# A change to a kernel

A Trainium2 kernel in raw Bass. Each change is traced through the code before it is run; then its result is given, and at the end why.

## The inputs

The reference program's inputs, by name, type and shape:

~~~text
x: float32 [2, 1024, 256]
cond_1024: float32 [2, 256]
L0_attn_Wq: float32 [256, 256]
L0_attn_Wk: float32 [256, 256]
L0_attn_Wv: float32 [256, 256]
L0_attn_conv_q: float32 [256, 4]
L0_attn_conv_k: float32 [256, 4]
L0_attn_conv_v: float32 [256, 4]
L0_attn_Wb: float32 [256, 4]
L0_attn_fir_s: float32 [256, 3]
L0_attn_fir_m: float32 [256, 15]
L0_attn_fir_l: float32 [256, 64]
L0_attn_gW1: float32 [5376, 512]
L0_attn_gb1: float32 [512]
L0_attn_gW2: float32 [512, 20]
L0_attn_gb2: float32 [20]
L0_attn_log_tau: float32 [4]
L0_attn_eps_logit: float32 [4, 5]
L0_attn_norm_w: float32 [64]
L0_attn_Wo: float32 [256, 256]
L0_cond2_W: float32 [256, 512]
L0_cond2_b: float32 [256]
L0_cond2_alpha: float32 [256]
L0_ffn_gate_w: float32 [8, 256]
L0_ffn_gate_b: float32 [8]
L0_ffn_w1: float32 [8, 1024, 256]
L0_ffn_b1: float32 [8, 1024]
L0_ffn_w2: float32 [8, 256, 1024]
L0_ffn_b2: float32 [8, 256]
~~~

## The kernel

This version passes the check below. Parts that the changes do not touch are left out, as marked.

~~~python
from collections import namedtuple
from contextlib import ExitStack
import numpy as np
import concourse.bass as bass
from concourse import mybir
F32 = mybir.dt.float32
ALU = mybir.AluOpType
ACT = mybir.ActivationFunctionType
AX = mybir.AxisListType
P = 128
B, T, D = 2, 1024, 256
C = D // P
J = C * B
H, DV = 4, 64
NP = 5
NS = 4
SUB = 4
# ... lines 18 to 22 left out
CH = 64
CHUNKS = T // CH
HF = 512
E, EH = 8, 1024
N = 512
# ... lines 28 to 30 left out
EARLY = 3
# ... lines 32 to 34 left out
def load_and_spike(nc, d, m):
# ... lines 36 to 38 left out
    UNITS = PARTS * J
    RING = J
    HALF = float(1.5 * 2 ** 23)
    I16 = mybir.dt.int16
    with ExitStack() as own:
        sb = lambda n, s, t=F32: own.enter_context(nc.sbuf_tensor("spike_" + n, s, t))
        sem = lambda n: m.early.enter_context(nc.semaphore("spike_" + n))
# ... lines 46 to 66 left out
        CHUNKS = W_TILES // W_CHUNK
# ... lines 68 to 76 left out
        w_in = [sem(f"gate_w_in{i}") for i in range(2)]
# ... lines 78 to 102 left out
        def _(act):
            act.wait_ge(edge_set, 2 * RING + 3)
            act.wait_ge(x_in, 5 * 16)
            def slope(u):
                if u >= 2:
                    act.wait_ge(summed, u - 1)
                nc.scalar.activation(rate4[u % 2][:], x_of(u), ACT.Relu, scale=float(SUB * DT)).then_inc(rated4, 1)
# ... lines 110 to 116 left out
            def first_count(u):
# ... lines 118 to 121 left out
                nc.scalar.activation(count[i][:, 2:].rearrange("p (t s) -> p s t", s=SUB), line[u % 2][:], ACT.Relu,
                                     bias=mid[:]).then_inc(rounded, 1)
# ... lines 124 to 159 left out
        def _(pe):
            pe.wait_ge(x_in, 5 * 16)
            for ch in range(CHUNKS):
                pe.wait_ge(w_in[ch % 2], 16 * (ch // 2 + 1))
                for i in range(W_CHUNK):
                    pair, a = divmod(ch * W_CHUNK + i, NS // 2)
                    at = P - 64 * a - pair
# ... lines 167 to 172 left out
        def _(dve):
# ... lines 174 to 177 left out
            def lines(u):
# ... lines 179 to 184 left out
                nc.vector.tensor_scalar(rate1[i][:], x_of(u), 0.0, DT, ALU.max, ALU.mult).then_inc(rated, 1)
# ... lines 186 to 238 left out
            with dve.If(wrong > 0):
                nc.vector.tensor_copy(v, v0[:]).then_inc(exact, 1)
                with dve.Fori(0, T) as t:
                    for k in range(SUB):
                        at = t * (6 * SUB + 1) + (6 * k + 1)
                        dve.wait_ge(exact, at)
                        nc.vector.scalar_tensor_tensor(u, m.xT[:, :, bass.ds(t, 1)].rearrange("p j o -> p (j o)"),
                                                       0.0, v, ALU.max, ALU.bypass).then_inc(exact, 1)
                        dve.wait_ge(exact, at + 1)
                        nc.vector.scalar_tensor_tensor(u, u, DT, v, ALU.mult, ALU.add).then_inc(exact, 1)
                        dve.wait_ge(exact, at + 2)
                        nc.vector.tensor_scalar(n, u, HALF, HALF, ALU.add, ALU.subtract).then_inc(exact, 1)
                        dve.wait_ge(exact, at + 3)
                        nc.vector.tensor_tensor(more, n, u, ALU.is_gt).then_inc(exact, 1)
                        dve.wait_ge(exact, at + 4)
                        nc.vector.tensor_tensor(s, n, more, ALU.subtract).then_inc(exact, 1)
                        dve.wait_ge(exact, at + 5)
                        nc.vector.tensor_tensor(v, u, s, ALU.subtract).then_inc(exact, 1)
                    nc.vector.tensor_scalar(m.hs[:, :, bass.ds(t, 1)].rearrange("p j o -> p (j o)"), s, PER_DT, None,
                                            ALU.mult).then_inc(exact, 1)
            dve.wait_ge(joined, 4)
def project(nc, d, m):
    with ExitStack() as own:
        sb = lambda n, s: own.enter_context(nc.sbuf_tensor("proj_" + n, s, F32))
        sem = lambda n: m.middle.enter_context(nc.semaphore("proj_" + n))
# ... lines 264 to 285 left out
        UNITS = [(i, j) for i in range(3) for j in range(J)]
# ... lines 287 to 293 left out
        def _(sp):
            for x in m.done_with:
                sp.sem_clear(x)
            for i, (a, cw) in enumerate(((d.Wq, d.conv_q), (d.Wk, d.conv_k), (d.Wv, d.conv_v))):
                sp.dma_start(w[:, i], a.rearrange("(c p) n -> p c n", p=P)).then_inc(w_in, 16)
                sp.dma_start(wc[:, i], cw.rearrange("(c p) n -> p c n", p=P)).then_inc(w_in, 16)
            sp.dma_start(wb4[:], d.Wb.rearrange("(c p) n -> p c n", p=P)).then_inc(w_in, 16)
            sp.dma_start(pick[:], d.c_pick).then_inc(w_in, 16)
            sp.dma_start(spread, d.c_spread).then_inc(w_in, 16)
        @block.tensor
        def _(pe):
            pe.wait_ge(w_in, 9 * 16)
# ... lines 306 to 341 left out
        def _(act):
# ... lines 343 to 351 left out
            for u in range(len(UNITS)):
# ... lines 353 to 358 left out
                if u == LAG + NORMED:
                    act.wait_ge(sum_ready, NORMED)
                    nc.scalar.activation(nrm[:], ps[0:ROWS, :], ACT.Sqrt, bias=m.eps6[0:ROWS, :]).then_inc(root_ready, 1)
# ... lines 362 to 364 left out
            for e in range(2):
                for half in range(2):
                    to = m.beta[e * DV:(e + 1) * DV].rearrange("p (i h) (c b) -> p i h c b", h=2, b=B)
                    nc.scalar.activation(to[:, :, half], by_head[half * DV:(half + 1) * DV, :, :, :, e],
                                         ACT.Sigmoid).then_inc(beta_ready, 1)
# ... lines 370 to 372 left out
        def _(dve):
            dve.wait_ge(w_in, 9 * 16)
            dve.wait_ge(padded, 1)
            for u, (i, j) in enumerate(UNITS):
# ... lines 377 to 381 left out
                nc.vector.tensor_scalar(out, pre[:, u % 2, 0:T], wc[:, i, c, 0:1], None, ALU.mult).then_inc(conv_step, 1)
                for k in range(1, KQ):
                    dve.wait_ge(conv_step, (KQ - 1) * u + k)
                    nc.vector.scalar_tensor_tensor(out, pre[:, u % 2, k:k + T], wc[:, i, c, k:k + 1], out,
                                                   ALU.mult, ALU.add).then_inc(conv_step if k < KQ - 1 else conv_ready, 1)
# ... lines 387 to 389 left out
            for g in range(GROUPS):
# ... lines 391 to 394 left out
                nc.vector.tensor_tensor(x, x, pb[g % 2][:], ALU.mult).then_inc(unit_ready, 1)
            dve.wait_ge(unit_ready, GROUPS)
def fir(nc, d, m):
# ... lines 398 to 403 left out
    RING = 3
    S_TAPS = FIR[0]
    with ExitStack() as own:
        sb = lambda n, s: own.enter_context(nc.sbuf_tensor("fir_" + n, s, F32))
        sem = lambda n: m.middle.enter_context(nc.semaphore("fir_" + n))
# ... lines 409 to 413 left out
        v_bank, y_bank, z_bank, s_bank = (
            [own.enter_context(nc.psum_tensor(f"fir_{n}_bank{i}", [P, N], F32)) for i in range(2)] for n in "vyzs")
# ... lines 416 to 440 left out
        def _(pool):
# ... lines 442 to 444 left out
            pool.wait_ge(short_ready, J)
# ... lines 446 to 451 left out
        def _(pe):
            for i in range(V_BANKS):
                if i >= 2:
                    pe.wait_ge(vt_ready, i - 1)
                for w in range(2 * i, 2 * i + 2):
                    b, t0 = w // CHUNKS, w % CHUNKS * CH
                    for c in range(C):
                        at = w % 2 * D + c * P
# ... lines 460 to 473 left out
            def turned(n):
# ... lines 475 to 481 left out
            def short_turned(i):
                pe.wait_ge(short_ready, J)
                if i >= 2:
                    pe.wait_ge(s_ready, i - 1)
                for a in range(2 * i, 2 * i + 2):
                    b, t0 = divmod(a * P, T)
                    for c in range(C):
                        at = a % 2 * D + c * P
# ... lines 490 to 499 left out
        def _(act):
# ... lines 501 to 504 left out
            def short_out(i):
                act.wait_ge(s_psum, i + 1)
                nc.scalar.copy(m.path[:, 2 * i:2 * i + 2, 0, :],
                               s_bank[i % 2][:].rearrange("p (a v) -> p a v", v=D)).then_inc(s_ready, 1)
# ... lines 509 to 517 left out
        def _(dve):
            dve.wait_ge(taps_in, 16)
            for j in range(J):
                out = short[:, j, :]
                nc.vector.tensor_scalar(out, m.v[:, j, FPAD - S_TAPS + 1:FPAD - S_TAPS + 1 + T], taps[:, j // B, 0:1], None,
                                        ALU.mult).then_inc(short_step, 1)
            for k in range(1, S_TAPS):
                off = FPAD - S_TAPS + 1 + k
                for j in range(J):
                    out = short[:, j, :]
                    dve.wait_ge(short_step, (k - 1) * J + j + 1)
                    nc.vector.scalar_tensor_tensor(out, m.v[:, j, off:off + T], taps[:, j // B, k:k + 1], out, ALU.mult,
                                                   ALU.add).then_inc(short_step if k < S_TAPS - 1 else short_ready, 1)
            dve.wait_ge(short_ready, J)
# ... lines 532 to 540 left out
def attend(nc, d, m):
    g = m.mix
    PH = NP * H
    HALF = CHUNKS // 2
    CJ = HALF * J
    BLK = CH // 2
    PER = N // BLK
    with ExitStack() as own:
        sb = lambda n, s: own.enter_context(nc.sbuf_tensor("delta_" + n, s, F32))
        sem = lambda n: m.whole.enter_context(nc.semaphore("delta_" + n))
# ... lines 551 to 560 left out
        turned = sb("turned", [P, CJ, BLK])
# ... lines 562 to 564 left out
        loc, kt, rest, us, state = ([sb(f"{n}{i}", [P, J, CH]) for i in range(2)]
                                    for n in ("loc", "kt", "rest", "us", "state"))
        bank = lambda n: own.enter_context(nc.psum_tensor("delta_" + n, [P, N], F32))
# ... lines 568 to 580 left out
        MIDS = CJ * BLK // N
# ... lines 582 to 586 left out
        def _(sp):
# ... lines 588 to 593 left out
            sp.dma_start(g.w1h[:], d.gW1[0:D, :].rearrange("(c p) n -> p c n", p=P)).then_inc(g.w1h_in, 16)
# ... lines 595 to 597 left out
        def _(pool):
# ... lines 599 to 605 left out
            for h in range(2):
                pool.wait_ge(turned_ready, h + 1)
                for x in range(2):
                    nc.gpsimd.tensor_copy(tt[blk(1, x), h * CJ:(h + 1) * CJ, x * BLK:(x + 1) * BLK],
                                          turned[blk(1, x)]).then_inc(tt_ready, 1)
        @block.tensor
        def _(pe):
# ... lines 613 to 631 left out
            def mids(h):
# ... lines 633 to 636 left out
                for g in range(MIDS):
                    for x in range(CJ // MIDS):
                        cj = g * CJ // MIDS + x
                        for e in range(2):
                            last = nc.tensor.matmul(p_bank[g][blk(e, 1), x * BLK:(x + 1) * BLK], off[h][blk(e, 0), cj, :],
                                                    top[blk(e, 0), cj, :], start=(x == 0), stop=True,
                                                    skip_group_check=True)
                    last.then_inc(mid_psum, 1)
            def lows(h):
                pe.wait_ge(turned_ready, h + 1)
                for g in range(MIDS):
                    pe.wait_ge(mid_ready, 2 * (h * MIDS + g) + 2)
                    for x in range(CJ // MIDS):
                        cj = g * CJ // MIDS + x
                        for e in range(2):
                            last = nc.tensor.matmul(p_bank[g][blk(e, 0), x * BLK:(x + 1) * BLK], mid[blk(e, 1), cj, :],
                                                    turned[blk(e, 1), cj, :], start=(x == 0), stop=True,
                                                    skip_group_check=True)
# ... lines 655 to 681 left out
            def change(n):
# ... lines 683 to 726 left out
        def _(act):
# ... lines 728 to 744 left out
            def low_out(h):
                for g in range(MIDS):
                    act.wait_ge(low_psum, h * MIDS + g + 1)
                    for e in range(2):
                        at = h * CJ + g * CJ // MIDS
                        nc.scalar.copy(tt[blk(e, 0), at:at + CJ // MIDS, BLK:],
                                       p_bank[g][blk(e, 0), :].rearrange("p (x i) -> p x i", i=BLK)).then_inc(low_ready, 1)
            def tt_out(h):
# ... lines 753 to 755 left out
                for x in range(2):
                    nc.scalar.copy(tt[blk(0, x), h * CJ:(h + 1) * CJ, x * BLK:(x + 1) * BLK],
                                   turned[blk(0, x)]).then_inc(tt_ready, 1)
# ... lines 759 to 773 left out
            nc.scalar.activation(tmp[:, 2, 0:H], tmp[:, 1, 0:H], ACT.Ln, bias=m.ones[:, 0:1]).then_inc(g.soft_exp, 1)
            nc.scalar.activation(tmp[:, 3, :], raw_in[:, 1, :], ACT.Sigmoid).then_inc(g.soft_exp, 1)
# ... lines 776 to 779 left out
            for n in range(CHUNKS):
                i, half = divmod(n, 2)
                act.wait_ge(r_psum, n + 1)
                nc.scalar.copy(rest[n % 2][:], r_bank).then_inc(rest_ready, 1)
# ... lines 784 to 787 left out
                if n < CHUNKS - 1:
                    act.wait_ge(s_psum, n + 1)
                    nc.scalar.copy(state[(n + 1) % 2][:], s_bank).then_inc(state_ready, 1)
# ... lines 791 to 803 left out
        def _(dve):
            dve.wait_ge(upto_in, 16)
            GROW = 2 * (BLK - 1)
            def fetch(h):
# ... lines 808 to 820 left out
                nc.vector.tensor_tensor(below[:], below[:], beta[:].unsqueeze(2).broadcast_to([P, BLK, BLK]),
                                        ALU.mult).then_inc(scaled, 1)
                dve.wait_ge(scaled, h + 1)
                dve.wait_ge(set_, 2 * h + 2)
            def grow(h, q):
# ... lines 826 to 829 left out
                nc.vector.tensor_tensor(more, below[:, q + 1:, q].unsqueeze(2).broadcast_to([P, left, w]),
                                        inv[:, q, 0:w].unsqueeze(1).broadcast_to([P, left, w]), ALU.mult).then_inc(grown_ready, 1)
                dve.wait_ge(grown_ready, h * (BLK - 1) + q + 1)
                nc.vector.tensor_tensor(inv[:, q + 1:, 0:w], inv[:, q + 1:, 0:w], more, ALU.subtract).then_inc(inv_ready, 1)
            def send(h):
                dve.wait_ge(inv_ready, (h + 1) * (BLK - 1))
                nc.vector.tensor_tensor(inv[:], inv[:], beta[:].unsqueeze(1).broadcast_to([P, BLK, BLK]),
                                        ALU.mult).then_inc(inv_scaled, 1)
# ... lines 838 to 844 left out
                nc.vector.transpose(turned[:].rearrange("p n r -> p r n"), inv[:]).then_inc(turned_ready, 1)
            def local(n):
                dve.wait_ge(l_psum, n + 1)
                nc.vector.tensor_tensor(loc[n % 2][:], l_bank, upto[:].unsqueeze(1).broadcast_to([P, J, CH]),
                                        ALU.mult).then_inc(loc_ready, 1)
            def sums(a):
                at = lambda x: g.st[:, a, x:x + EARLY * H]
# ... lines 852 to 855 left out
                nc.vector.tensor_reduce(at(32), by_head(sq[:, a % 2]), AX.X, ALU.add).then_inc(g.sums, 1)
            def temperature():
                tau = raw_in[:, 0, 0:H]
                dve.wait_ge(g.small_in, 32)
                nc.vector.tensor_scalar(tmp[:, 1, 0:H], tau, -1.0, None, ALU.mult).then_inc(g.small, 1)
                dve.wait_ge(g.small, 1)
                nc.vector.tensor_tensor(tmp[:, 0, 0:H], tmp[:, 1, 0:H], tau, ALU.max).then_inc(g.small, 1)
            def mix_constants():
# ... lines 864 to 867 left out
                nc.vector.tensor_scalar(g.eps[:], tmp[:, 3, :], 0.2, None, ALU.mult).then_inc(g.small, 1)
# ... lines 869 to 873 left out
                nc.vector.tensor_scalar(tmp[:, 2, 0:H], tmp[:, 1, 0:H], -1.0, 1.0, ALU.mult, ALU.add).then_inc(g.small, 1)
# ... lines 875 to 877 left out
                nc.vector.tensor_scalar(m.w1s[0:96, :], m.w1s[0:96, :], 1.0 / DV, None, ALU.mult).then_inc(g.w1s_scaled, 1)
# ... lines 879 to 903 left out
def mix_room(nc, m, life):
    g = Shared()
    PH = NP * H
    sb = lambda n, s: life.enter_context(nc.sbuf_tensor("mix_" + n, s, F32))
    sem = lambda n: m.whole.enter_context(nc.semaphore("mix_" + n))
# ... lines 909 to 916 left out
def mix(nc, d, m):
    TILES = N // P
    CHUNKS = B * T // N
    PH = NP * H
    g = m.mix
    with ExitStack() as own:
        sb = lambda n, s: own.enter_context(nc.sbuf_tensor("mix_" + n, s, F32))
        sem = lambda n: m.whole.enter_context(nc.semaphore("mix_" + n))
        sq = sb("path_sq", [P, 2, NP, D])
# ... lines 926 to 928 left out
        wo = sb("wo", [P, C, D])
# ... lines 930 to 934 left out
        o = sb("o", [P, TILES, D])
        o2 = sb("o2", [P, TILES, D])
# ... lines 937 to 939 left out
        bank = lambda n: own.enter_context(nc.psum_tensor(n, [P, N], F32))
        st_bank = bank("st_bank")
        lg_bank = bank("lg_bank")
        hid_bank = [bank(f"hid_bank{i}") for i in range(2)]
        ot_bank = [bank(f"ot_bank{i}") for i in range(2)]
        wo_bank = [bank(f"wo_bank{i}") for i in range(C)]
        names = ("g_in", "wo_scaled", "x_in", "sq_ready", "sq_sums", "norm_ready", "st_psum", "st_ready", "hid_psum", "gelu_ready",
                 "lg_psum", "soft", "shifted", "exp_ready", "probs_ready", "weighted", "adding", "mixed", "squared",
# ... lines 948 to 955 left out
        def _(sp):
# ... lines 957 to 963 left out
            for c in range(C):
                sp.dma_start(m.xT[:, c * B:(c + 1) * B, :], d.xT[c * P:(c + 1) * P]).then_inc(s.x_in, 16)
            sp.wait_ge(s.x_in, 16 * C)
        @block.gpsimd
        def _(pool):
            for a in range(CHUNKS * TILES):
# ... lines 970 to 973 left out
                nc.gpsimd.tensor_tensor(x, x, w, ALU.mult).then_inc(s.weighted, 1)
        @block.scalar
        def _(act):
# ... lines 977 to 987 left out
            def expo(n):
                act.wait_ge(s.shifted, 2 * n + 1)
                nc.scalar.activation(lg[:], lg[:], ACT.Exp).then_inc(s.exp_ready, 1)
            def norm(n):
                act.wait_ge(s.sq_sums, TILES * (n + 1))
                st = g.st[:, n * TILES:(n + 1) * TILES]
                nc.scalar.activation(st[:, :, 96:96 + PH], st[:, :, 32:32 + PH], ACT.Sqrt,
                                     bias=m.tiny[:]).then_inc(s.norm_ready, 1)
            def root(n):
# ... lines 997 to 999 left out
                nc.scalar.activation(rs[:], ms[:], ACT.Sqrt, bias=m.eps5[:], scale=1.0 / DV).then_inc(s.root_ready, 1)
            def turned_back(a):
                act.wait_ge(s.ot_psum, a + 1)
                k = a % TILES
                nc.scalar.copy(o_t[:, :, k * P:(k + 1) * P],
                               ot_bank[k % 2][:, 0:D].rearrange("p (c t) -> p c t", c=C)).then_inc(s.ot_ready, 1)
# ... lines 1006 to 1026 left out
        def _(pe):
            def hidden(n):
                b, t0 = where(n)
                pe.wait_ge(s.norm_ready, n + 1)
                for k in range(TILES):
                    last = nc.tensor.transpose(st_bank[:, k * P:(k + 1) * P], g.st[:, n * TILES + k, :], m.eye[:])
                last.then_inc(s.st_psum, 1)
                for f in range(HF // P):
                    if n or f >= 2:
                        pe.wait_ge(s.gelu_ready, 4 * n + f - 1)
                    for c in range(C):
                        nc.tensor.matmul(hid_bank[f % 2][:], g.w1h[:, c, f * P:(f + 1) * P],
                                         m.hs[:, c * B + b, t0:t0 + N], start=(c == 0), stop=False)
# ... lines 1040 to 1052 left out
            def turn_back(a):
# ... lines 1054 to 1057 left out
                for c in range(C):
                    last = nc.tensor.transpose(ot_bank[k % 2][:, c * P:(c + 1) * P], o[:, k, c * P:(c + 1) * P],
                                               m.eye[:])
# ... lines 1061 to 1081 left out
        def _(dve):
            def sums(a):
                now = late(a)
                at = lambda x: g.st[:, a, x:x + PH].rearrange("q (p h) -> q p h", h=H)[:, now.start:]
                x = path(a)[:, now.start:].rearrange("q p (h v) -> q p h v", v=DV)
                nc.vector.tensor_reduce(at(0), x, AX.X, ALU.add)
                nc.vector.tensor_reduce(at(64), x, AX.X, ALU.add, apply_absolute_value=True)
                dve.wait_ge(s.sq_ready, a + 1)
                nc.vector.tensor_reduce(at(32), sq[:, a % 2, now.start:].rearrange("q p (h v) -> q p h v", v=DV), AX.X,
                                        ALU.add).then_inc(s.sq_sums, 1)
            def scores(n):
# ... lines 1093 to 1099 left out
                nc.vector.tensor_tensor(rows(lg), rows(lg), each(g.itau), ALU.mult).then_inc(s.soft, 1)
# ... lines 1101 to 1103 left out
                nc.vector.tensor_tensor(flat, flat, top[:].unsqueeze(2).broadcast_to([P, TILES * H, NP]),
                                        ALU.subtract).then_inc(s.shifted, 1)
            def probs(n):
# ... lines 1107 to 1114 left out
                nc.vector.tensor_tensor(flat(lg), flat(lg), top[:].unsqueeze(2).broadcast_to([P, TILES * H, NP]),
                                        ALU.mult).then_inc(s.soft, 1)
                dve.wait_ge(s.soft, SOFT * n + 6)
                nc.vector.tensor_tensor(rows(lg), rows(lg), each(g.keep), ALU.mult).then_inc(s.shifted, 1)
                dve.wait_ge(s.shifted, 2 * n + 2)
# ... lines 1120 to 1135 left out
            def normed(n):
                dve.wait_ge(s.root_ready, n + 1)
                nc.vector.reciprocal(rs[:], rs[:]).then_inc(s.rs_ready, 1)
                dve.wait_ge(s.rs_ready, n + 1)
                x = o[:].rearrange("q t (h v) -> q (t h) v", v=DV)
                nc.vector.tensor_tensor(x, x, rs[:].unsqueeze(2).broadcast_to([P, TILES * H, DV]),
                                        ALU.mult).then_inc(s.on_ready, 1)
            def residual(n):
                b, t0 = where(n)
                dve.wait_ge(s.x_in, 16 * C)
                for c in range(C):
                    x = m.xT[:, c * B + b, t0:t0 + N]
                    dve.wait_ge(s.wo_psum, C * n + c + 1)
                    nc.vector.tensor_tensor(x, x, wo_bank[c][:], ALU.add).then_inc(s.z_ready, 1)
            for a in range(TILES):
                sums(a)
            dve.wait_ge(s.g_in, LOADS * 16)
            flat_wo = wo[:].rearrange("p c n -> p (c n)")
            nc.vector.tensor_scalar(flat_wo, flat_wo, nw[:], None, ALU.mult).then_inc(s.wo_scaled, 1)
            for i in range(CHUNKS + 1):
                if i + 1 < CHUNKS:
                    for k in range(TILES):
                        sums((i + 1) * TILES + k)
                if i:
                    for k in range(TILES):
                        combine((i - 1) * TILES + k)
                    squares(i - 1)
                    normed(i - 1)
                if i < CHUNKS:
                    scores(i)
                    probs(i)
                if i:
# ... lines 1168 to 1174 stand in the diff
    with ExitStack() as own:
        sb = lambda n, s: own.enter_context(nc.sbuf_tensor("recur_" + n, s, F32))
        sem = lambda n: m.whole.enter_context(nc.semaphore("recur_" + n))
        wg = sb("wg", [P, 2 * C, D])
        bias = sb("bias_g", [P, C])
        alpha = sb("alpha", [P, C])
        leak = sb("leak", [P, C])
# ... lines 1182 to 1191 stand in the diff
        one = sb("one_step", [P, 3, J])
# ... lines 1193 to 1220 stand in the diff
            sp.dma_start(wg[:], d.wgT.rearrange("(k p) n -> p k n", p=P)).then_inc(s.w_in, 16)
            sp.dma_start(bias[:], d.bg).then_inc(s.w_in, 16)
            sp.dma_start(alpha[:], d.alpha).then_inc(s.w_in, 16)
            sp.dma_start(start[:], d.condT.rearrange("(c p) b -> p c b", p=P)).then_inc(s.w_in, 16)
# ... lines 1225 to 1231 stand in the diff
        W_IN = 16 * 4
        @block.tensor
        def _(pe):
            for i in range(UNITS):
                for a in range(2 * i, 2 * i + 2):
                    b, t0 = divmod(a * P, T)
                    for c in range(C):
                        at_c = a % 2 * D + c * P
                        last = nc.tensor.transpose(bank[i][:, at_c:at_c + P], m.xT[:, c * B + b, t0:t0 + P], m.eye[:])
                last.then_inc(s.turned, 1)
            pe.wait_ge(s.w_in, W_IN)
            for u in range(UNITS):
                b, t0, c = unit(u)
                pe.wait_ge(s.turned_out, u + 1)
                for k in range(C):
# ... lines 1247 to 1265 stand in the diff
            pe.wait_ge(s.verdict, 3)
            apart = pe.value_load(found_int[0:1, 0:1], min_val=0, max_val=1)
            with pe.If(apart > 0):
                with pe.Fori(0, T) as t:
                    pe.wait_ge(s.seq_h, t + 1)
                    for c in range(C):
                        for k in range(C):
                            last = nc.tensor.matmul(bank[0][:, c * B:(c + 1) * B], wg[:, k, c * P:(c + 1) * P],
                                                    m.h[:, k * B:(k + 1) * B, bass.ds(t, 1)].rearrange("p b o -> p (b o)"),
                                                    start=(c == 0 and k == 0), stop=(k == C - 1), skip_group_check=True)
                    last.then_inc(s.seq_psum, 1)
            pe.wait_ge(s.verdict, 3)
        @block.scalar
        def _(act):
            act.wait_ge(s.w_in, W_IN)
# ... lines 1281 to 1287 stand in the diff
                act.wait_ge(s.zw_psum, u + 1)
                nc.scalar.activation(zw[:, c * B + b, t0:t0 + N], bank[u][:], ACT.Identity,
                                     bias=bias[:, c:c + 1]).then_inc(s.zw_ready, 1)
# ... lines 1291 to 1306 stand in the diff
                nc.scalar.activation(out, out, ACT.Identity, bias=leak[:, c:c + 1],
                                     scale=leak_neg[:, c:c + 1]).then_inc(s.j_ready, 1)
            for u in range(ALL + LAG_F):
                if u < ALL:
# ... lines 1311 to 1317 stand in the diff
                with act.Fori(0, T) as t:
                    act.wait_ge(s.seq_a, t + 1)
                    nc.scalar.activation(one[:, 1, :], one[:, 0, :], ACT.Sigmoid).then_inc(s.seq_g, 1)
                    act.wait_ge(s.seq_u, 2 * t + 2)
                    nc.scalar.activation(m.h[:, :, bass.ds(t + 1, 1)].rearrange("p j o -> p (j o)"), one[:, 2, :],
                                         ACT.Tanh).then_inc(s.seq_h, 1)
# ... lines 1324 to 1337 stand in the diff
                if u >= LAG_ADD:
                    move(u - LAG_ADD)
        @block.vector
# ... lines 1341 to 1374 stand in the diff
                    argument(u)
                if u >= LAG_SCAN:
                    solve(u - LAG_SCAN)
            for r in range(UNITS):
                dve.wait_ge(s.res_ready, ALL - UNITS + r + 1)
                nc.vector.tensor_reduce(worst[:, r:r + 1], rest[:, r, :], AX.X, ALU.max,
                                        apply_absolute_value=True).then_inc(s.worst_ready, 1)
            dve.wait_ge(s.worst_ready, UNITS)
            nc.vector.tensor_scalar(fine[:], worst[:], TOL, None, ALU.is_le).then_inc(s.fine_ready, 1)
            dve.wait_ge(s.fine_psum, 1)
            nc.vector.tensor_reduce(found[:, 0:1], bank[0][:, 0:UNITS], AX.X, ALU.add).then_inc(s.verdict, 1)
            dve.wait_ge(s.verdict, 1)
            nc.vector.tensor_scalar(found[:, 1:2], found[:, 0:1], P * UNITS - 0.5, None, ALU.is_lt).then_inc(s.verdict, 1)
            dve.wait_ge(s.verdict, 2)
            nc.vector.tensor_copy(found_int[:], found[0:1, 1:2]).then_inc(s.verdict, 1)
            dve.wait_ge(s.verdict, 3)
            dve.wait_ge(s.h_ready, UNITS + ALL)
            apart = dve.value_load(found_int[0:1, 0:1], min_val=0, max_val=1)
            with dve.If(apart > 0):
                nc.vector.tensor_copy(one[:, 0, :], m.h[:, :, 0]).then_inc(s.seq_h, 1)
                at_t = lambda x, t: x[:, :, bass.ds(t, 1)].rearrange("p j o -> p (j o)")
                with dve.Fori(0, T) as t:
                    dve.wait_ge(s.seq_h, t + 1)
                    nc.vector.tensor_tensor(one[:, 2, :], at_t(m.h, t), leak_j[:], ALU.mult).then_inc(s.seq_hl, 1)
                    dve.wait_ge(s.seq_psum, t + 1)
                    nc.vector.tensor_tensor(one[:, 0, :], bank[0][:, 0:J], at_t(zw, t), ALU.add).then_inc(s.seq_a, 1)
                    dve.wait_ge(s.seq_g, t + 1)
                    nc.vector.tensor_tensor(one[:, 1, :], one[:, 1, :], at_t(m.xT, t), ALU.mult).then_inc(s.seq_u, 1)
                    dve.wait_ge(s.seq_u, 2 * t + 1)
                    dve.wait_ge(s.seq_hl, t + 1)
                    nc.vector.tensor_tensor(one[:, 2, :], one[:, 2, :], one[:, 1, :], ALU.add).then_inc(s.seq_u, 1)
            dve.wait_ge(s.verdict, 3)
def experts(nc, d, m, out):
# ... lines 1408 to 1410 left out
    with ExitStack() as own:
        sb = lambda n, s: own.enter_context(nc.sbuf_tensor("moe_" + n, s, F32))
        sem = lambda n: m.whole.enter_context(nc.semaphore("moe_" + n))
        I32 = mybir.dt.int32
        w2 = sb("w2", [P, E, K2, D])
        b1 = sb("b1", [P, E, K2])
        b2 = sb("b2", [P, E, D])
# ... lines 1418 to 1420 left out
        before = sb("before", [P, P])
# ... lines 1422 to 1433 left out
        first = sb("first", [P, E])
# ... lines 1435 to 1445 left out
        RING = 4
        row = sb("row", [P, RING, D])
        xin = [sb(f"xin{i}", [P, D]) for i in range(2)]
        zin = [sb(f"zin{i}", [P, D]) for i in range(2)]
# ... lines 1450 to 1452 left out
        y = [sb(f"y{i}", [P, D]) for i in range(2)]
        tr_bank = [own.enter_context(nc.psum_tensor(f"x_tr{i}", [P, N], F32)) for i in range(2)]
        hid_bank = [own.enter_context(nc.psum_tensor(f"x_hid{i}", [P, N], F32)) for i in range(2)]
        x_bank = own.enter_context(nc.psum_tensor("x_x", [P, D], F32))
        y_bank = own.enter_context(nc.psum_tensor("x_y", [P, D], F32))
        names = ("small_in", "w2_in", "b2_in", "cleared", "lg_psum", "r", "count_psum", "slots_ready", "slot_psum",
                 "tokens_ready", "eid_ready", "turned", "row_ready", "picked", "x_psum", "xt_ready", "hid_psum", "hid_ready",
# ... lines 1460 to 1468 left out
        def tokens(x, a, c):
            b, t0 = divmod(a * P, T)
            off = x.shape[2] - T
            return x[:, c * B + b, off + t0:off + t0 + P]
        @block.sync
        def _(sp):
            sp.dma_start(gw[:], d.gate_wT.rearrange("(c p) e -> p c e", p=P)).then_inc(s.small_in, 16)
            sp.dma_start(gb[:], d.gate_b.partition_broadcast(P)).then_inc(s.small_in, 16)
            for to, x in ((order, d.c_order), (before, d.c_before), (edges, d.c_edges), (ids, d.c_ids),
# ... lines 1478 to 1519 left out
        def _(pe):
# ... lines 1521 to 1526 left out
            def turn(a):
                if a >= 2:
                    pe.wait_ge(s.row_ready, a - 1)
                for c in range(C):
                    last = nc.tensor.transpose(tr_bank[a % 2][:, c * P:(c + 1) * P], tokens(m.h, a, c), m.eye[:])
                last.then_inc(s.turned, 1)
# ... lines 1533 to 1536 left out
            nc.tensor.matmul(hid_bank[0][:, 0:TILES * E], before[:], flat, start=True, stop=True)
# ... lines 1538 to 1548 left out
            def turn_in(g):
# ... lines 1550 to 1552 left out
                for c in range(C):
                    last = nc.tensor.transpose(x_bank[:, c * P:(c + 1) * P], xin[g % 2][:, c * P:(c + 1) * P], m.eye[:])
# ... lines 1555 to 1572 left out
            def turn_hidden(g):
                for n in range(2):
                    pe.wait_ge(s.hid_ready, g * 2 + (n + 1))
                    for k in range(K2 // 2):
                        kk = n * (K2 // 2) + k
                        last = nc.tensor.transpose(tr_bank[n][:, k * P:(k + 1) * P], hid[:, kk * P:(kk + 1) * P], m.eye[:])
# ... lines 1579 to 1594 left out
        def _(act):
            for a in range(TILES):
                act.wait_ge(s.turned, a + 1)
                if a >= RING:
                    act.wait_ge(row_out[a % RING], 16 * (a // RING))
                nc.scalar.copy(row[:, a % RING, :], tr_bank[a % 2][:, 0:D]).then_inc(s.row_ready, 1)
# ... lines 1601 to 1603 left out
            for g in range(BLOCKS):
# ... lines 1605 to 1607 left out
                for k in range(K2):
                    act.wait_ge(s.ht_psum, g * 2 + (k // (K2 // 2) + 1))
                    nc.scalar.activation(ht[:, k, :], tr_bank[k // (K2 // 2)][:, k % (K2 // 2) * P:(k % (K2 // 2) + 1) * P],
                                         ACT.Relu, bias=b1[:, bass.ds(e, 1), k]).then_inc(s.ht_ready, 1)
        @block.vector
        def _(dve):
# ... lines 1614 to 1624 left out
            nc.vector.tensor_tensor(lg[:], lg[:], wide(order), ALU.mult).then_inc(s.picked, 1)
# ... lines 1626 to 1642 left out
            nc.vector.memset(first[:, 0:1], 0.0).then_inc(s.r, 1)
            for e in range(E - 1):
                dve.wait_ge(s.r, n + 3 + e)
                nc.vector.tensor_tensor(first[:, e + 1:e + 2], first[:, e:e + 1], nblk[:, e:e + 1], ALU.add).then_inc(s.r, 1)
            n += E + 2
            dve.wait_ge(s.r, n)
            nc.vector.scalar_tensor_tensor(place[:], wide(first), float(P), cum[:, 0:TILES, :], ALU.mult,
# ... lines 1650 to 1654 left out
            nc.vector.tensor_tensor(place[:], place[:], hot[:], ALU.mult).then_inc(s.r, 1)
# ... lines 1656 to 1665 left out
            nc.vector.scalar_tensor_tensor(at_line[:], top[:], float(-P), slot[:], ALU.mult, ALU.add).then_inc(s.r, 1)
            nc.vector.tensor_tensor(in_block[:, :, 0, :], in_block[:, :, 1, :],
                                    token[:].unsqueeze(2).broadcast_to([P, TILES, BLOCKS]), ALU.mult).then_inc(s.slots_ready, 1)
# ... lines 1669 to 1673 left out
            nc.vector.tensor_tensor(upto[:], first[:].unsqueeze(1).broadcast_to([P, BLOCKS, E]),
# ... lines 1675 to 1682 left out
            nc.vector.tensor_scalar(empty[:], x_bank[:, BLOCKS:2 * BLOCKS], float(-2 * TOK), float(2 * TOK), ALU.mult,
# ... lines 1684 to 1719 left out
def constants():
    eye = np.eye(P, dtype=np.float32)
# ... lines 1722 to 1739 left out
def bands(taps):
    k = taps.shape[1]
    at = np.arange(P)[:, None] - CH - np.arange(CH)[None, :] + k - 1
    inside = (at >= 0) & (at < k)
    return np.where(inside, taps[:, np.clip(at, 0, k - 1)], np.float32(0)).transpose(1, 0, 2)
def layer_kernel(nc, ins, out):
    d = namedtuple("Inputs", ins)(**ins)
    with ExitStack() as ctx:
        def sb(name, shape, life=ctx):
            return life.enter_context(nc.sbuf_tensor(name, shape, F32))
# ... lines 1750 to 1753 left out
        m.eye = sb("eye", [P, P])
# ... lines 1755 to 1758 left out
        m.xT = sb("xT", [P, J, T])
        consts_in = ctx.enter_context(nc.semaphore("consts_in"))
        with ExitStack() as attn:
            m.w1s = sb("w1s", [P, HF], attn)
            m.hs = sb("hs", [P, J, T], attn)
            with nc.Block() as block:
                @block.sync
                def _(sp):
                    sp.dma_start(m.eye[:], d.c_eye).then_inc(consts_in, 16)
# ... lines 1768 to 1826 left out
~~~

## The check

Each version is built for the chip and then run in the instruction-level simulator with its race detector on. The run must end, and the outputs must be finite and agree with the reference within bounds. A version can fail by a data race, a semaphore race, a deadlock, NaN or inf, wrong values, a read of memory that it has not written, or a refusal by the build. The simulator fills memory that was never written with NaN and refuses most reads of bytes that still belong to an earlier tile.

## Change 1, to the kernel above

~~~diff
--- before.py
+++ after.py
@@ -1168,7 +1168,7 @@
                     residual(i - 1)
             dve.wait_ge(s.z_ready, C * CHUNKS)
 def recur(nc, d, m):
-    SWEEPS, TOL = 7, 1.6e-5
+    SWEEPS, SLOPES, TOL = 7, 4, 1.6e-5
     HALVES = T // N
     UNITS = B * HALVES * C
     ALL = SWEEPS * UNITS
@@ -1182,10 +1182,11 @@
         leak_neg = sb("leak_neg", [P, C])
         leak_j = sb("leak_j", [P, J])
         zw = sb("zw", [P, J, T])
-        other = sb("h_other", [P, J, 1 + T])
+        gate = sb("gate", [P, 4, N])
+        slopes = sb("slopes", [P, UNITS, N])
         step = sb("step", [P, UNITS, N])
         rest = sb("rest", [P, UNITS, N])
-        change = sb("change", [P, UNITS, N])
+        change = sb("change", [P, J, 1 + T])
         worst = sb("worst", [P, UNITS])
         fine = sb("fine", [P, UNITS])
         found = sb("found5", [P, 2])
@@ -1193,28 +1194,22 @@
         start = sb("h_start", [P, C, B])
         found_int = own.enter_context(nc.sbuf_tensor("found5_int", [1, 1], mybir.dt.int32))
         bank = [own.enter_context(nc.psum_tensor(f"r_bank{i}", [P, N], F32)) for i in range(8)]
-        names = ("w_in", "ahead", "turned", "turned_out", "rows_out", "leaks", "zw_psum", "zw_ready", "h_ready", "a_psum", "g_ready", "gz_ready",
+        names = ("w_in", "ahead", "turned", "turned_out", "rows_out", "zeroed", "leaks", "zw_psum", "zw_ready", "h_ready", "a_psum", "g_ready", "gz_ready",
                  "u_ready", "f_ready", "sq_ready", "j_ready", "res_ready", "change_ready", "worst_ready",
                  "fine_ready", "fine_psum", "verdict", "seq_h", "seq_psum", "seq_a", "seq_g", "seq_u", "seq_hl")
         s = namedtuple("RecurSemaphores", names)(*(sem(n) for n in names))
-        state = (other, m.h)
         RING = 4
-        a_bank = bank[:RING]
-        j_bank = bank[RING:]
         LAG_F, LAG_R, LAG_SCAN, LAG_ADD = 1, 1, 2, 3
         def unit(u):
             bn, c = divmod(u % UNITS, C)
             b, n = divmod(bn, HALVES)
             return b, n * N, c
-        def before(u):
+        def shifted(x, u, k=None):
             b, t0, c = unit(u)
-            return state[u // UNITS % 2][:, c * B + b, t0:t0 + N]
-        def at(u):
+            return x[:, (c if k is None else k) * B + b, t0:t0 + N]
+        def at(x, u):
             b, t0, c = unit(u)
-            return state[u // UNITS % 2][:, c * B + b, 1 + t0:1 + t0 + N]
-        def after(u):
-            b, t0, c = unit(u)
-            return state[(u // UNITS + 1) % 2][:, c * B + b, 1 + t0:1 + t0 + N]
+            return x[:, c * B + b, 1 + t0:1 + t0 + N]
         block = own.enter_context(nc.Block())
         @block.sync
         def _(sp):
@@ -1225,7 +1220,7 @@
             for i in range(UNITS):
                 sp.wait_ge(s.turned_out, i + 1)
                 sp.dma_start(m.z_rows[2 * i * P:2 * (i + 1) * P, :].rearrange("(a p) n -> p a n", p=P),
-                             change[:, i, :].rearrange("p (a n) -> p a n", n=D)).then_inc(s.rows_out, 16)
+                             rest[:, i, :].rearrange("p (a n) -> p a n", n=D)).then_inc(s.rows_out, 16)
             for e in range(E):
                 sp.dma_start(m.w1[:, e], d.w1T[e].rearrange("(c p) n -> p c n", p=P)).then_inc(s.ahead, 16)
             sp.wait_ge(s.ahead, 16 * E)
@@ -1247,19 +1242,20 @@
                     last = nc.tensor.matmul(bank[u][:], wg[:, C + k, c * P:(c + 1) * P], m.xT[:, k * B + b, t0:t0 + N],
                                             start=(k == 0), stop=(k == C - 1))
                 last.then_inc(s.zw_psum, 1)
-            pe.wait_ge(s.zw_ready, UNITS)
-            pe.wait_ge(s.leaks, 5)
+            pe.wait_ge(s.leaks, 4)
             for u in range(ALL):
-                b, t0, c = unit(u)
-                out = a_bank[u % RING][:]
-                if u >= RING:
-                    pe.wait_ge(s.f_ready, u - RING + 1)
-                nc.tensor.matmul(out, m.eye[:], zw[:, c * B + b, t0:t0 + N], start=True, stop=False)
-                pe.wait_ge(s.h_ready, u - u % C + C)
+                c = u % C
+                if u < UNITS:
+                    pe.wait_ge(s.zw_ready, u + 1)
+                    pe.wait_ge(s.h_ready, u - c + C)
+                else:
+                    pe.wait_ge(s.g_ready, u - UNITS + 1)
+                    pe.wait_ge(s.change_ready, u - UNITS - c + C)
+                    pe.wait_ge(s.zeroed, 1)
+                x = m.h if u < UNITS else change
                 for k in range(C):
-                    last = nc.tensor.matmul(out, wg[:, k, c * P:(c + 1) * P],
-                                            state[u // UNITS % 2][:, k * B + b, t0:t0 + N], start=False,
-                                            stop=(k == C - 1))
+                    last = nc.tensor.matmul(bank[u % UNITS][:], wg[:, k, c * P:(c + 1) * P], shifted(x, u, k), start=False,
+                                            stop=(k == C - 1), skip_group_check=True)
                 last.then_inc(s.a_psum, 1)
             pe.wait_ge(s.fine_ready, 1)
             nc.tensor.matmul(bank[0][:, 0:UNITS], m.ones[:], fine[:], start=True, stop=True).then_inc(s.fine_psum, 1)
@@ -1281,7 +1277,7 @@
             for u in range(UNITS):
                 b, t0, c = unit(u)
                 j = c * B + b
-                nc.scalar.activation(state[0][:, j, 1 + t0:1 + t0 + N], m.xT[:, j, t0:t0 + N], ACT.Tanh,
+                nc.scalar.activation(m.h[:, j, 1 + t0:1 + t0 + N], m.xT[:, j, t0:t0 + N], ACT.Tanh,
                                      scale=0.5).then_inc(s.h_ready, 1)
             for u in range(UNITS):
                 b, t0, c = unit(u)
@@ -1291,16 +1287,20 @@
             act.wait_ge(s.leaks, 2)
             act.wait_ge(s.zw_ready, UNITS)
             def sigmoid(u):
+                c = u % C
                 act.wait_ge(s.a_psum, u + 1)
-                nc.scalar.activation(a_bank[u % RING][:], a_bank[u % RING][:], ACT.Sigmoid).then_inc(s.g_ready, 1)
+                nc.scalar.activation(gate[:, u % RING, :], bank[u % UNITS][:], ACT.Sigmoid,
+                                     bias=bias[:, c:c + 1]).then_inc(s.g_ready, 1)
             def value(u):
                 act.wait_ge(s.u_ready, u + 1)
-                nc.scalar.activation(step[:, u % UNITS, :], a_bank[u % RING][:], ACT.Tanh).then_inc(s.f_ready, 1)
+                if u >= UNITS:
+                    act.wait_ge(s.res_ready, u - UNITS + 1)
+                nc.scalar.activation(step[:, u % UNITS, :], gate[:, u % RING, :], ACT.Tanh).then_inc(s.f_ready, 1)
             def slope(u):
                 c = u % C
-                out = j_bank[u % RING][:]
-                if u >= RING:
-                    act.wait_ge(s.change_ready, u - RING + 1)
+                out = slopes[:, u % UNITS, :]
+                if u >= UNITS:
+                    act.wait_ge(s.change_ready, u - UNITS + 1)
                 act.wait_ge(s.f_ready, u + 1)
                 nc.scalar.activation(out, step[:, u % UNITS, :], ACT.Square).then_inc(s.sq_ready, 1)
                 act.wait_ge(s.sq_ready, u + 1)
@@ -1311,7 +1311,8 @@
                     sigmoid(u)
                 if u >= LAG_F:
                     value(u - LAG_F)
-                    slope(u - LAG_F)
+                    if u - LAG_F < SLOPES * UNITS:
+                        slope(u - LAG_F)
             act.wait_ge(s.verdict, 3)
             apart = act.value_load(found_int[0:1, 0:1], min_val=0, max_val=1)
             with act.If(apart > 0):
@@ -1324,14 +1325,18 @@
             act.wait_ge(s.verdict, 3)
         @block.gpsimd
         def _(pool):
+            nc.gpsimd.memset(change[:, :, 0], 0.0).then_inc(s.zeroed, 1)
             pool.wait_ge(s.h_ready, UNITS)
+            pool.wait_ge(s.rows_out, 16 * UNITS)
             def residual(u):
                 pool.wait_ge(s.f_ready, u + 1)
-                nc.gpsimd.tensor_tensor(rest[:, u % UNITS, :], step[:, u % UNITS, :], at(u),
+                if u >= UNITS:
+                    pool.wait_ge(s.h_ready, u + 1)
+                nc.gpsimd.tensor_tensor(rest[:, u % UNITS, :], step[:, u % UNITS, :], at(m.h, u),
                                         ALU.subtract).then_inc(s.res_ready, 1)
             def move(u):
                 pool.wait_ge(s.change_ready, u + 1)
-                nc.gpsimd.tensor_tensor(after(u), at(u), change[:, u % UNITS, :], ALU.add).then_inc(s.h_ready, 1)
+                nc.gpsimd.tensor_tensor(at(m.h, u), at(m.h, u), at(change, u), ALU.add).then_inc(s.h_ready, 1)
             for u in range(ALL + LAG_ADD):
                 if LAG_R <= u < ALL + LAG_R:
                     residual(u - LAG_R)
@@ -1341,34 +1346,36 @@
         def _(dve):
             for i in range(UNITS):
                 dve.wait_ge(s.turned, i + 1)
-                nc.vector.tensor_copy(change[:, i, :], bank[i][:]).then_inc(s.turned_out, 1)
+                nc.vector.tensor_copy(rest[:, i, :], bank[i][:]).then_inc(s.turned_out, 1)
             dve.wait_ge(s.w_in, W_IN)
             nc.vector.tensor_scalar(leak[:], alpha[:], -1.0, 1.0, ALU.mult, ALU.add).then_inc(s.leaks, 1)
             dve.wait_ge(s.leaks, 1)
             nc.vector.tensor_scalar(leak_neg[:], leak[:], -1.0, None, ALU.mult).then_inc(s.leaks, 1)
             nc.vector.tensor_copy(leak_j[:].rearrange("p (c b) -> p c b", b=B),
                                   leak[:].unsqueeze(2).broadcast_to([P, C, B])).then_inc(s.leaks, 1)
-            for x in state:
-                nc.vector.tensor_copy(x[:, :, 0], start[:].rearrange("p c b -> p (c b)")).then_inc(s.leaks, 1)
-            dve.wait_ge(s.leaks, 5)
+            nc.vector.tensor_copy(m.h[:, :, 0], start[:].rearrange("p c b -> p (c b)")).then_inc(s.leaks, 1)
+            dve.wait_ge(s.leaks, 4)
             dve.wait_ge(s.h_ready, UNITS)
-            dve.wait_ge(s.rows_out, 16 * UNITS)
             def argument(u):
                 b, t0, c = unit(u)
-                x = a_bank[u % RING][:]
+                x = gate[:, u % RING, :]
                 dve.wait_ge(s.g_ready, u + 1)
                 nc.vector.tensor_tensor(x, x, m.xT[:, c * B + b, t0:t0 + N], ALU.mult).then_inc(s.gz_ready, 1)
                 dve.wait_ge(s.gz_ready, u + 1)
-                nc.vector.scalar_tensor_tensor(x, before(u), leak[:, c:c + 1], x, ALU.mult, ALU.add).then_inc(s.u_ready, 1)
+                if u >= UNITS:
+                    dve.wait_ge(s.h_ready, u + 1)
+                nc.vector.scalar_tensor_tensor(x, shifted(m.h, u), leak[:, c:c + 1], x, ALU.mult, ALU.add).then_inc(s.u_ready, 1)
             def solve(u):
                 b, t0, c = unit(u)
                 r = u % UNITS
-                first = 0.0 if t0 == 0 else change[:, r - C, N - 1:N]
-                dve.wait_ge(s.j_ready, u + 1)
+                first = 0.0 if t0 == 0 else change[:, c * B + b, t0:t0 + 1]
+                if u < SLOPES * UNITS:
+                    dve.wait_ge(s.j_ready, u + 1)
                 dve.wait_ge(s.res_ready, u + 1)
                 if t0:
                     dve.wait_ge(s.change_ready, u - C + 1)
-                nc.vector.tensor_tensor_scan(change[:, r, :], j_bank[u % RING][:], rest[:, r, :], first,
+                dve.wait_ge(s.a_psum, min(u - c + (C if t0 else 2 * C), ALL))
+                nc.vector.tensor_tensor_scan(at(change, u), slopes[:, r, :], rest[:, r, :], first,
                                              ALU.mult, ALU.add).then_inc(s.change_ready, 1)
             for u in range(ALL + LAG_SCAN):
                 if u < ALL:
~~~

### Trace

1. Hunks in order.
- `SLOPES = 4` is added.
- `other` goes. `gate` [P,4,N] and `slopes` [P,UNITS,N] come. `change` becomes [P,J,1+T].
- Semaphore `zeroed` is added. `state`, `a_bank`, `j_bank`, `before` and `after` go; `shifted` and `at(x, u)` come.
- SP stores `z_rows` out of `rest`.
- PE adds its products onto `bank[u % UNITS]` with `start=False`, from `m.h` in the first sweep and from `change` later.
- ACT sets up `m.h` in place, puts the gate in `gate` with a bias, and stops `slope` after sweep 3.
- Pool memsets column 0 of `change`, waits `rows_out`, and updates `m.h` in place.
- DVE stages into `rest`, drops one `leaks` increment, and gains waits on `h_ready` and `a_psum`.

2. Sizes. UNITS = 2·2·2 = 8 and ALL = 56. Units run (b0,n0,c0), (b0,n0,c1), (b0,n1,c0), (b0,n1,c1), then the same for b1. There are eight banks, one per unit, and each output is 512 fp32, exactly one bank.

3. Space. Removed: `other`, 16400 B. Added: 8192 + 16384 + 16 for `change`. The growth is 8192 B. The tensors that live across blocks are partly left out, so the total cannot be formed.

4. Is the accumulation algebraically right? `bank[u]` first receives the z product (`start=(k == 0)`). Sweep 0 adds Wg·h0 and later sweeps add Wg·change, which is Wg times the current h. The bias, formerly carried by `zw`, enters by `bias=bias[:, c:c + 1]`. The PSUM page says a matmul without the first flag adds where the written bit is set; the z matmul set it over all 512 columns. ACT reads do not change the bits. `zw` keeps its bias for the sequential branch. The sum is sound.

5. PE on the banks. For u = 0, `zw_ready` 1 means ACT has read bank 0. For u = 8, `g_ready` 1 means `sigmoid(0)` has read bank 0; for u = 55, `g_ready` 48 means `sigmoid(47)`. `sigmoid(u)` waits `a_psum` u+1. Before the z product, `turned_out` u+1 frees the bank from the DVE copy. The final count matmul on bank 0 waits `fine_ready`, behind every `g_ready` wait on DVE. No bank overlap is left.

6. PE on `m.h` in sweep 0. u = 0 waits `h_ready` 2; u = 2 reads columns 512..1023 and waits 4, which covers column 512 from units 0 and 1. Column 0 is covered by `leaks` 4: leak, leak_neg, leak_j and the start column make exactly four.

Can Pool overwrite too soon? `move(0)` follows `solve(0)`, which waits `a_psum` min(0+4, 56) = 4, so units 0..3 have read. For u = 2 the count is 2+2 = 4, for u = 3 it is 3-1+2 = 4, and for u = 4 it is 8. Closed for both halves.

7. PE on `change`. u = 8 needs `change_ready` 2, u = 10 needs 4, u = 55 needs 55-8-1+2 = 48. Column 0 comes from the Pool memset behind `zeroed` 1, and no scan writes it because `at` starts at 1. The overwriter `solve(8)` waits `a_psum` 12, so PE units 8..11, including the readers of column 512, are finished. `solve(55)` waits 56, which PE reaches.

8. `change` between DVE and Pool. `move(0)` reads it, and `solve(8)` rewrites it. `argument(8)`, two DVE trips earlier, waited `h_ready` 9 = 8 + `move(0)`. In the last sweep `argument(48)` waits 49, meaning moves 0..40. The scan seed `change[:, c * B + b, t0:t0 + 1]` is column 512, the last of the earlier half, ordered by `change_ready` u-1. That is right.

9. In-place `m.h` is the delicate access. `argument(10)` reads columns 512..1023 of channel 0, and `move(8)` writes columns 1..512. Could `move(8)` strike first? `move(8)` waits `change_ready` 9, incremented by `solve(8)`. DVE issues `solve(8)` at trip 10, after `argument(10)` in the same trip. The tensor engine page states VectorE is strict FIFO, and the vector page that the next op does not start until the pipe is empty, so the read is over before that increment. `argument(11)` and `solve(9)` stand likewise at trip 11. LAG_SCAN 2 equals C, so the margin is exact but sufficient. The value is also the right sweep's: `h_ready` 11 includes moves 0..2.

10. Pool against itself. `residual(8)` waits `h_ready` 9, so it sees `move(0)`. `move(8)` comes later, behind that same wait, and waits `change_ready` 9, itself behind `res_ready` 9 in `solve(8)`. `rest[0]` rewritten by `residual(8)`: Pool already waited `change_ready` 1 in `move(0)`, so `solve(0)` has read it. The first writes to `rest` wait `rows_out` 128, all eight stores; DVE dropped that wait because it no longer writes the staged buffer afterwards.

11. ACT buffers. `gate[u % 4]` is rewritten by `sigmoid(u)` after `value(u-4)`, three trips earlier on the same engine. With `slope` gone for u ≥ 32, the `f_ready` self-wait goes too. Does that open anything? The remaining pair is an earlier read and a later write on ScalarE, ordered through `value(u-2)`, which waits `u_ready` u-1 from `argument(u-2)`, itself behind `g_ready` u-1 of `sigmoid(u-2)`, issued after `value(u-4)`; DVE's writes of that slot were waited through `u_ready`. `step[u % 8]` rewritten by `value(u)` waits `res_ready` u-7, and its other reader, the Square in `slope(u-8)`, is covered by ACT's own `sq_ready` wait. `slopes[r]` rewritten for u = 8..31 waits `change_ready` u-7.

12. `solve(32)` and later read slots of sweep 3 without waiting `j_ready`. `solve(31)` already waited 32, the largest count the 32 slopes produce, and nothing rewrites them. No printed wait asks for more.

13. Deadlock? DVE trip 8: `argument(8)` needs `g_ready` 9, thus PE u = 8, thus `change_ready` 2 from trips 2 and 3. Its `h_ready` 9 needs `move(0)` at Pool trip 3. Trip 10: `solve(8)` needs PE u = 11, which needs `change_ready` 4, met at trip 5. Trip 14: `solve(12)` needs PE u = 15 and `change_ready` 8, met at trip 9. ACT trip 9: `value(8)` needs `res_ready` 1 and `slope(8)` needs `change_ready` 1. Each wait points backward. Pool's `rows_out` depends only on the copies and SP.

14. Counts with two writers: `h_ready` gets 8 from ACT and then Pool's, and Pool begins only after waiting 8. `UNITS + ALL` = 64 remains correct.

15. Legality. Pool touches SBUF only. The DVE operands now come from SBUF and start at partition 0. The scan writes SBUF at fp32 alignment. The column memset is a plain strided [P,J].

16. Values. Frozen slopes in sweeps 4..6 change only the speed of convergence; the residual is still step minus h. `worst` is tested against TOL, and a miss enters the unchanged sequential branch, which waits `h_ready` 64 and rebuilds `m.h` from column 0. PSUM rounding over six additions is small against the tolerance.

17. Weighing. No fault was found. The riskiest new access is `move(8)` over column 512 against `argument(10)`, closed by `solve(u - LAG_SCAN)` standing after `argument(u)` on the FIFO Vector queue. What remains is unseen space and semaphore totals, and convergence, which the sequential branch backs. The forecast is a pass.

Verdict before the run: it passes the check (chance of passing: 83 in 100).

### Result

The version passed the check. It also gave the right result on a Trainium2 chip.

## Why change 1 passed

A near version failed with a semaphore race:

~~~text
SemaphoreRace: DVE (I-6206) waits for semaphore $225 recur_leaks >= 1, which can be met by Pool (I-5910) (incremented it to 1) and also by DVE (I-6204) (incremented it to 2): on hardware the wait may pass after either.
~~~

From that version to this one:

~~~diff
--- before.py
+++ after.py
@@ -1195,5 +1195,5 @@
         found_int = own.enter_context(nc.sbuf_tensor("found5_int", [1, 1], mybir.dt.int32))
         bank = [own.enter_context(nc.psum_tensor(f"r_bank{i}", [P, N], F32)) for i in range(8)]
-        names = ("w_in", "ahead", "turned", "turned_out", "rows_out", "leaks", "zw_psum", "zw_ready", "h_ready", "a_psum", "g_ready", "gz_ready",
+        names = ("w_in", "ahead", "turned", "turned_out", "rows_out", "zeroed", "leaks", "zw_psum", "zw_ready", "h_ready", "a_psum", "g_ready", "gz_ready",
                  "u_ready", "f_ready", "sq_ready", "j_ready", "res_ready", "change_ready", "worst_ready",
                  "fine_ready", "fine_psum", "verdict", "seq_h", "seq_psum", "seq_a", "seq_g", "seq_u", "seq_hl")
@@ -1243,5 +1243,5 @@
                                             start=(k == 0), stop=(k == C - 1))
                 last.then_inc(s.zw_psum, 1)
-            pe.wait_ge(s.leaks, 5)
+            pe.wait_ge(s.leaks, 4)
             for u in range(ALL):
                 c = u % C
@@ -1252,4 +1252,5 @@
                     pe.wait_ge(s.g_ready, u - UNITS + 1)
                     pe.wait_ge(s.change_ready, u - UNITS - c + C)
+                    pe.wait_ge(s.zeroed, 1)
                 x = m.h if u < UNITS else change
                 for k in range(C):
@@ -1325,5 +1326,5 @@
         @block.gpsimd
         def _(pool):
-            nc.gpsimd.memset(change[:, :, 0], 0.0).then_inc(s.leaks, 1)
+            nc.gpsimd.memset(change[:, :, 0], 0.0).then_inc(s.zeroed, 1)
             pool.wait_ge(s.h_ready, UNITS)
             pool.wait_ge(s.rows_out, 16 * UNITS)
@@ -1354,5 +1355,5 @@
                                   leak[:].unsqueeze(2).broadcast_to([P, C, B])).then_inc(s.leaks, 1)
             nc.vector.tensor_copy(m.h[:, :, 0], start[:].rearrange("p c b -> p (c b)")).then_inc(s.leaks, 1)
-            dve.wait_ge(s.leaks, 5)
+            dve.wait_ge(s.leaks, 4)
             dve.wait_ge(s.h_ready, UNITS)
             def argument(u):
~~~

The place that could most easily break is the new writer of column 0 of `change`. The change gives that initialisation to Pool: `nc.gpsimd.memset(change[:, :, 0], 0.0).then_inc(s.zeroed, 1)`. It has its own semaphore, and PE meets it with `pe.wait_ge(s.zeroed, 1)` before it reads `change`. `leaks` therefore counts only the four printed DVE instructions, and `dve.wait_ge(s.leaks, 1)` can be met only by the write of `leak`, which `leak_neg` then reads.

The near version let the memset increment `leaks` too, with totals of 5. Pool does not wait before its memset, so it can arrive first. The message says so: Pool (I-5910) took the count to 1, DVE (I-6204, likely the `leak` instruction) took it to 2, and the wait at I-6206 could pass after either. In the first case `leak_neg` could read `leak` before it is written. `act.wait_ge(s.leaks, 2)` was open to the same miscount; the message does not name it, so that is not run.

The rule comes from the message and the code: where every increment is 1, as here, a wait for a partial count is safe only if each increment that it does not count is ordered after the wait or after the increments that it counts.

The trace in hindsight. The forecast was right. Step 6 counted `leaks` and found "exactly four", and step 7 put column 0 "behind `zeroed` 1"; together these are the separation that matters. Neither step asked who could meet `leaks` at 1 or 2. Step 14 put that question only to `h_ready`.

Step 9 is false in "the next op does not start until the pipe is empty": the vector page adds that a next op which is not held starts earlier. The closing fact is strict FIFO with `solve(8)` issued after `argument(10)`. Step 15 is too wide in "The DVE operands now come from SBUF": the staging copies into `rest` and the reduction into `found` still read PSUM banks. Step 16's "six additions" covers only sweeps 1 to 6; with sweep 0, seven sweeps add onto the z product in each bank.

Step 3 rested on left-out allocations and step 16 on an unproved rounding and convergence estimate. The pass settles that space sufficed and that the values agreed within the check, in the simulator and on the chip.

To carry over. When an initialisation is given to another engine, check every partial-count wait on the semaphore that it increments, not only the final total. If an unordered engine's increment can stand in for the producer's, give the step its own semaphore and a wait at its reader, or order it after that wait or after the increments that the wait counts, or have the wait count it too.
